# A change to a kernel

A Trainium2 kernel in Tile for eight cores. Each change is traced through the code before it is run; then its result is given, and at the end why.

## The inputs

From the reference program:

~~~python
kernel_name = 'mk_adj_preln_d2_adj_r2_bf4812'
~~~

The reference program's inputs, by name, type and shape, before any split over the cores:

~~~text
x: bfloat16 [8192, 128]
adj: bfloat16 [8192, 8192]
L0_gnn_h: bfloat16 [8192, 128]
L1_gnn_W_msg: bfloat16 [128, 128]
L1_gnn_b_msg: bfloat16 [128]
L1_gnn_W_ih: bfloat16 [384, 128]
L1_gnn_W_hh: bfloat16 [384, 128]
L1_gnn_b_ih: bfloat16 [384]
L1_gnn_b_hh: bfloat16 [384]
~~~

## The kernel

This version passes the check below.

~~~python
import random
from collections import Counter
from concourse import mybir
from concourse.replica_groups import get_cc_xor_peer_info
BF = mybir.dt.bfloat16
F32 = mybir.dt.float32
ACT = mybir.ActivationFunctionType
ALU = mybir.AluOpType
ENG = mybir.EngineType
CORES = ("core_a", "core_b", "hbm")
def input_shard_spec():
    return {"adj": (CORES, None), "x": (CORES, None), "L0_gnn_h": (CORES, None)}
def kernel(tc, ins, outs):
    nc = tc.nc
    adj, x, h = ins["adj"], ins["x"], ins["L0_gnn_h"]
    out = outs[0]
    def rows(ap):
        return ap.rearrange("(p t) f -> p (t f)", t=8)
    adj_v = adj.rearrange("(m b e) (R q k) -> b R e q m k", m=128, b=4, e=2, R=8, q=4)
    out_v = out.rearrange("(R p t) f -> p R (t f)", R=8, p=128, t=8)
    with (
        tc.sbuf_pool(name="big", bufs=1) as big,
        tc.sbuf_pool(name="land", bufs=6) as land,
        tc.sbuf_pool(name="const", bufs=1) as cp,
        tc.sbuf_pool(name="work", bufs=2) as wp,
        tc.sbuf_pool(name="gates", bufs=2) as gp,
        tc.psum_pool(name="psl1", bufs=1) as psl1,
        tc.psum_pool(name="psl0", bufs=2) as psl0,
        tc.psum_pool(name="psg", bufs=1) as psg,
        tc.psum_pool(name="pst", bufs=2) as pst,
    ):
        T = [big.tile([128, 32, 256], F32, name=f"T{b}") for b in range(4)]
        H0 = [big.tile([128, 8, 256], BF, name=f"H0_{k}") for k in range(4)]
        M1 = [big.tile([128, 8, 128], BF, name=f"M1_{t}") for t in range(8)]
        WHOLE = slice(0, 128)
        CUTS = [(WHOLE,), (slice(0, 64), slice(64, 128)), (slice(0, 96), slice(96, 128))]
        CUTS += [(slice(0, 64), slice(64, 96), slice(96, 128))]
        Y = [H0[b] for b in range(4)]
        xo = cp.tile([128, 8, 128], BF, name="xo")
        x_rows = rows(x)
        for k in range(2):
            nc.sync.dma_start(
                out=xo[:, 4 * k : 4 * k + 4, :].rearrange("p t f -> p (t f)"), in_=x_rows[:, 512 * k : 512 * k + 512]
            )
        ho = cp.tile([128, 8, 128], BF, name="ho")
        h0 = cp.tile([128, 8, 128], BF, name="h0")
        eps = cp.tile([128, 1], F32, name="eps")
        warm = cp.tile([128, 1], F32, name="warm")
        def stats(src, n, tag):
            st = wp.tile([128, n, 6], F32, name=f"st{tag}")
            mv = wp.tile([128, n, 2], F32, name=f"mv{tag}")
            for t in range(n):
                nc.vector.bn_stats(out=st[:, t, :], in_=src[:, t, :])
            for t in range(n):
                nc.vector.bn_aggr(out=mv[:, t, :], in_=st[:, t, :])
            return mv
        with (
            tc.collective(
                replica_groups=[list(range(8))], shared_outs=[t[:] for t in H0 + M1], sems=17
            ) as cc,
            tc.manual_schedule(engines={ENG.PE, ENG.DVE, ENG.Activation, ENG.Pool, ENG.SP}),
        ):
            def gather(k, dst, src):
                n = cc.remote_dma_broadcast_einops(dst, src, remote_sem=cc.sems[k], repeat="R p c -> S p R c")
                cc.wait_inc(cc.sems[k], n, acquire=[dst])
            def to_rank0(parts):
                count = Counter(k for k, *_ in parts)
                for arm in tc.SwitchCoreId([ENG.Pool, ENG.SP]):
                    me = arm.logical % 8
                    masks = [
                        get_cc_xor_peer_info(arm.logical - me + r, r, node_id_4=arm.node_id_4).peer_dma_mask
                        for r in range(8)
                    ]
                    peer = get_cc_xor_peer_info(arm.logical, me, node_id_4=arm.node_id_4)
                    waiting = []
                    for k, dst, ps, src, store in parts:
                        cc.remote_dma(
                            dst[ps, me, :], src, remote_sem=cc.sems[k], pid=peer.peer_pid,
                            routing_id=peer.peer_routing_id, dma_engine_mask=peer.peer_dma_mask,
                        )
                        waiting.append((dst[ps], store))
                        if me == 0 and len(waiting) == count[k]:
                            n = sum(bin(m).count("1") for m in masks) * count[k]
                            cc.wait_inc(cc.sems[k], n, acquire=[arrived for arrived, _ in waiting])
                            for arrived, store in waiting:
                                nc.sync.dma_start(out=store, in_=arrived)
                        if len(waiting) == count[k]:
                            waiting = []
            def load(k):
                t, R = divmod(k, 8)
                b, e = divmod(t, 2)
                A = land.tile([128, 4, 256], BF, name="A")
                nc.sync.dma_start(out=A[:], in_=adj_v[b, R, e])
                nc.vector.transpose(
                    out=T[b][:, 4 * R : 4 * R + 4, 128 * e : 128 * e + 128].rearrange("p c (r s) -> p s c r", s=4),
                    in_=A[:].rearrange("p s k -> p (s k)").bitcast(F32).rearrange("p (s r c) -> p s c r", s=4, c=4),
                )
            nc.vector.memset(eps[:], 1e-5)
            nc.vector.memset(warm[:], 1.0)
            nc.scalar.activation(warm[:], warm[:], ACT.Sqrt)
            def ln0_stats(k):
                mv = stats(xo[:, 2 * k : 2 * k + 2, :], 2, f"a{k}")
                sd = wp.tile([128, 2], F32, name=f"sd{k}")
                nc.scalar.activation(sd[:], mv[:, :, 1], ACT.Sqrt, bias=eps[:])
                return mv, sd
            def ln0_apply(k, mv, sd):
                rs = wp.tile([128, 2], F32, name=f"rs{k}")
                nc.vector.reciprocal(out=rs[:], in_=sd[:])
                hk = h0[:, 2 * k : 2 * k + 2, :]
                if k % 2 == 0:
                    for t in range(2):
                        nc.vector.tensor_scalar(
                            out=hk[:, t, :], in0=xo[:, 2 * k + t, :], scalar1=mv[:, t, 0:1], scalar2=rs[:, t : t + 1],
                            op0=ALU.subtract, op1=ALU.mult,
                        )
                    nc.vector.tensor_scalar_max(out=hk, in0=hk, scalar1=0.0)
                else:
                    nn = wp.tile([128, 2], F32, name=f"nn{k}")
                    nc.vector.scalar_tensor_tensor(
                        out=nn[:], in0=mv[:, :, 0], scalar=-1.0, in1=rs[:], op0=ALU.mult, op1=ALU.mult
                    )
                    for t in range(2):
                        nc.scalar.activation(
                            hk[:, t, :], xo[:, 2 * k + t, :], ACT.Relu, bias=nn[:, t : t + 1], scale=rs[:, t : t + 1]
                        )
                gather(k, H0[k][:], hk.rearrange("p t f -> p (t f)"))
            s0, s1 = ln0_stats(0), ln0_stats(1)
            ln0_apply(0, *s0)
            s2 = ln0_stats(2)
            ln0_apply(1, *s1)
            s3 = ln0_stats(3)
            ln0_apply(2, *s2)
            ln0_apply(3, *s3)
            nc.scalar.activation(warm[:], warm[:], ACT.Sigmoid)
            wn = cp.tile([128, 8, 128], BF, name="wn")
            wt = cp.tile([128, 8, 128], BF, name="wt")
            bias = cp.tile([128, 4], F32, name="bias")
            idf = cp.tile([128, 128], F32, name="idf")
            idb = cp.tile([128, 128], BF, name="idb")
            nc.gpsimd.memset(idf[:], 0.0)
            nc.gpsimd.affine_select(
                out=idf[:], in_=idf[:], compare_op=ALU.not_equal, fill=1.0, base=0,
                pattern=[[-1, 128]], channel_multiplier=1,
            )
            nc.gpsimd.memset(wn[:, 7, :], 0.0)
            HO = {8: (0, 256), 18: (256, 512), 37: (512, 1024)}
            def side_loads(k):
                if k == 5:
                    nc.sync.dma_start(out=wn[:, 0, :], in_=ins["L1_gnn_W_msg"][:, :])
                if k in HO:
                    lo, hi = HO[k]
                    nc.sync.dma_start(
                        out=ho[:].rearrange("p t f -> p (t f)")[:, lo:hi], in_=rows(h)[:, lo:hi]
                    )
                if k == 64:
                    for c in range(4):
                        for t, nm in ((1, "L1_gnn_W_ih"), (4, "L1_gnn_W_hh")):
                            nc.sync.dma_start(
                                out=wn[32 * c : 32 * c + 32, t : t + 3, :].rearrange("r t (a s) -> r (t a) s", s=32),
                                in_=ins[nm][:, 32 * c : 32 * c + 32].rearrange("(a r) s -> r a s", r=32),
                            )
                    nc.sync.dma_start(out=wn[0:3, 7, :], in_=ins["L1_gnn_b_ih"].rearrange("(o p) -> o p", o=3))
                    nc.sync.dma_start(out=wn[3:6, 7, :], in_=ins["L1_gnn_b_hh"].rearrange("(o p) -> o p", o=3))
                    nc.sync.dma_start(out=wn[6:7, 7, :], in_=ins["L1_gnn_b_msg"].rearrange("(o p) -> o p", o=1))
            wmT = wt[:, 0, :]
            wihT = [wt[:, 1 + i, :] for i in range(3)]
            whhT = [wt[:, 4 + i, :] for i in range(3)]
            bcol = cp.tile([128, 7], F32, name="bcol")
            b_r, b_z = bias[:, 0:1], bias[:, 1:2]
            b_in, b_hn, b_msg = bcol[:, 2:3], bcol[:, 5:6], bcol[:, 6:7]
            def weight_transposes(ts):
                for t in ts:
                    tp = pst.tile([128, 512], F32, name="tp")
                    tpb = tp[:].bitcast(BF)[:, 0:128]
                    nc.tensor.transpose(tpb, wn[:, t, :], idb[:])
                    if t < 7:
                        nc.scalar.copy(out=wt[:, t, :], in_=tpb)
                    else:
                        nc.scalar.copy(out=bcol[:], in_=tpb[:, 0:7])
                if 7 in ts:
                    nc.gpsimd.tensor_add(out=bias[:, 0:2], in0=bcol[:, 0:2], in1=bcol[:, 3:5])
            base = cp.tile([128, 8, 128], F32, name="base")
            x1 = base
            h1 = cp.tile([128, 8, 128], BF, name="h1")
            h1T = cp.tile([128, 8, 128], BF, name="h1T")
            acc1t = [psl1.tile([128, 512], F32, name=f"acc1_{b}") for b in range(2)]
            acc1 = [acc1t[b % 2][:, (b // 2) * 256 : (b // 2) * 256 + 256] for b in range(4)]
            def adjT(b, R, c, e):
                return T[b][:, 4 * R + c, :].bitcast(BF).rearrange("p (i e)->p i e", e=2)[:, :, e]
            def l0_mm(t, R, acc, js):
                b, e = divmod(t, 2)
                for j in js:
                    nc.tensor.matmul(
                        acc[:, 0:128], lhsT=adjT(b, R, j // 2, j % 2)[:, e * 128 : e * 128 + 128],
                        rhs=H0[j // 2][:, R, (j % 2) * 128 : (j % 2) * 128 + 128],
                        start=(R == 0 and j == 0), stop=(R == 7 and j == 7), skip_group_check=True,
                    )
            mhalf = cp.tile([128, 1], F32, name="mhalf")
            nc.gpsimd.memset(mhalf[:], -0.5)
            EARLY = (0,)
            unscaled, rstd, after_m = {}, {}, {}
            def post(t, acc):
                xt = x1[:, t, :]
                nc.vector.scalar_tensor_tensor(
                    out=xt, in0=acc[:, 0:128], scalar=0.9, in1=xt, op0=ALU.mult, op1=ALU.add
                )
                mv = stats(x1[:, t : t + 1, :], 1, "b")
                if t in EARLY:
                    hu = wp.tile([128, 128], BF, name="hu")
                    nc.vector.tensor_scalar(
                        out=hu[:], in0=xt, scalar1=mv[:, 0, 0:1], scalar2=0.0, op0=ALU.subtract, op1=ALU.max
                    )
                    unscaled[t] = hu
                rp = wp.tile([128, 1], F32, name="rp")
                ve = wp.tile([128, 1], F32, name="ve")
                nc.vector.tensor_scalar_add(out=ve[:], in0=mv[:, 0, 1:2], scalar1=1e-5)
                nc.gpsimd.tensor_tensor(out=rp[:], in0=ve[:], in1=mhalf[:], op=ALU.pow)
                nn = wp.tile([128, 1], F32, name="nn")
                nc.gpsimd.tensor_scalar(
                    out=nn[:], in0=rp[:], scalar1=mv[:, 0, 0:1], scalar2=-1.0, op0=ALU.mult, op1=ALU.mult
                )
                rstd[t] = rp
                later = [lambda: nc.scalar.activation(h1[:, t, :], xt, ACT.Relu, bias=nn[:], scale=rp[:])]
                if t in EARLY:
                    after_m[t] = later[0]
                else:
                    later[0]()
            def h_tr(src, dst):
                tp = pst.tile([128, 512], F32, name="tp")
                tpb = tp[:].bitcast(BF)[:, 0:128]
                nc.tensor.transpose(tpb, src, idb[:])
                nc.scalar.copy(out=dst, in_=tpb)
            def m_tr(t):
                if t in EARLY:
                    huT = wp.tile([128, 128], BF, name="huT")
                    h_tr(unscaled[t][:], huT[:])
                    unscaled[t] = huT
                else:
                    h1_tr(t)
            def h1_tr(t):
                h_tr(h1[:, t, :], h1T[:, t, :])
            def m_mm(t):
                mp = pst.tile([128, 512], F32, name="tp")
                hT = unscaled[t][:] if t in EARLY else h1T[:, t, :]
                nc.tensor.matmul(mp[:, 0:128], lhsT=hT, rhs=wmT, start=True, stop=True)
                m = wp.tile([128, 128], BF, name="m")
                if t in EARLY:
                    nc.scalar.mul(m[:], mp[:, 0:128], rstd[t][:])
                    after_m[t]()
                else:
                    nc.scalar.copy(out=m[:], in_=mp[:, 0:128])
                gather(4 + t, M1[t][:], m[:])
            opened = set()
            def l1_mm(t, b, es, half, ps=slice(0, 128), acc=None, key=None, last=False):
                c, e = divmod(t, 2)
                o = acc1_v[b][:, es, ps] if acc is None else acc
                key = b % 2 if key is None else key
                for R in range(4 * half, 4 * half + 4):
                    nc.tensor.matmul(
                        o, lhsT=M1[t][:, R, :], rhs=adjT(b, R, c, e).rearrange("k (e p) -> k e p", e=2)[:, es, ps],
                        start=(key not in opened), stop=(last and R == 4 * half + 3), skip_group_check=True,
                    )
                    opened.add(key)
            BOTH = slice(0, 2)
            acc1_v = [acc1[b].rearrange("f (e p) -> f e p", e=2) for b in range(4)]
            class Piece:
                def __init__(self, i, b, ps):
                    self.i, self.b, self.ps = i, b, ps
                    self.acc, self.bank = acc1_v[b][:, :, ps], b % 2
                    self.key = self.bank
                    if b == 3:
                        self.bank = i % 2
                        where = acc1[3] if self.bank else acc1[0]
                        self.acc = where[:, 0 : 2 * (ps.stop - ps.start)].rearrange("f (e p) -> f e p", e=2)
                        self.key = self.bank if i == 3 else f"piece {i}"
                    self.n = self.ps.stop - self.ps.start
                    self.hT = h1T[:, 2 * self.b : 2 * self.b + 2, self.ps]
                    self.zh, self.p1 = zhp[i % 2]
                def gate(self, nm, dt=F32):
                    return gp.tile([128, 2, 128], dt, name=nm)[:, :, self.ps]
                def last(self, half):
                    self.fill(7, BOTH, half, half == 1)
                def fill(self, t, es, half, last=False):
                    l1_mm(t, self.b, es, half, self.ps, self.acc[:, es, :], self.key, last)
                def relu(self):
                    self.msg = wp.tile([128, 2, self.n], BF, name=f"msg{self.n}")
                    nc.scalar.activation(self.msg[:], self.acc, ACT.Relu, bias=b_msg)
                def pre(self):
                    pool, names = (psg, ("ga", "gb")) if self.i % 2 == 0 else (psl0, ("acc0", "acc0"))
                    ga, gb = [pool.tile([128, 512], F32, name=nm) for nm in names]
                    n = self.n
                    self.g = g = [
                        gt[:, o : o + 2 * n].rearrange("f (e p) -> f e p", e=2)
                        for gt, o in ((ga, 0), (ga, 2 * n), (gb, 0), (gb, 2 * n))
                    ]
                    for k, first in ((0, True), (1, False), (3, True)):
                        nc.tensor.matmul(
                            g[k], lhsT=whhT[min(k, 2)], rhs=self.hT, start=first, stop=False, skip_group_check=True
                        )
                def gates(self):
                    for k in (0, 2, 1):
                        nc.tensor.matmul(
                            self.g[k], lhsT=wihT[k], rhs=self.msg[:], start=False, stop=True, skip_group_check=True
                        )
                def sig_r(self):
                    self.r = self.gate("gr")
                    nc.scalar.activation(self.r, self.g[0], ACT.Sigmoid, bias=b_r)
                def sig_z(self):
                    self.z = self.gate("gz", BF)
                    nc.scalar.activation(self.z, self.g[1], ACT.Sigmoid, bias=b_z)
                def rh(self):
                    self.n2 = self.gate("gn2")
                    nc.vector.scalar_tensor_tensor(
                        out=self.n2, in0=self.g[3], scalar=b_hn, in1=self.r, op0=ALU.add, op1=ALU.mult
                    )
                def add(self):
                    nc.vector.tensor_add(out=self.n2, in0=self.n2, in1=self.g[2])
                def tanh(self):
                    self.nn = self.gate("gnn", BF)
                    nc.scalar.activation(self.nn, self.n2, ACT.Tanh, bias=b_in)
                def zc(self):
                    self.c = self.gate("gzc", BF)
                    nc.vector.tensor_scalar(
                        out=self.c, in0=self.z, scalar1=-1.0, scalar2=1.0, op0=ALU.mult, op1=ALU.add
                    )
                def zhm(self):
                    nc.vector.tensor_mul(out=self.zh[:, :, self.ps], in0=self.z, in1=self.hT)
                def prod(self):
                    nc.vector.tensor_mul(out=self.p1[:, :, self.ps], in0=self.nn, in1=self.c)
                def total(self):
                    nc.vector.tensor_add(
                        out=self.p1[:, :, self.ps], in0=self.p1[:, :, self.ps], in1=self.zh[:, :, self.ps]
                    )
                def out_zh(self):
                    self.tp = pst.tile([128, 512], F32, name="tp")
                    self.back(self.zh, True, False)
                def out_p(self):
                    self.back(self.p1, False, True)
                def out_total(self):
                    self.tp = pst.tile([128, 512], F32, name="tp")
                    self.back(self.p1, True, True)
                def back(self, src, first, last):
                    for e in range(2):
                        nc.tensor.matmul(
                            self.tp[:, e * 128 : e * 128 + 128], lhsT=src[:, e, :], rhs=idb[:],
                            start=(first and e == 0), stop=last, skip_group_check=True,
                        )
                def send(self):
                    b, ps = self.b, self.ps
                    yb = cp.tile([128, 2, 128], BF, name=f"yb{self.i}")
                    nc.vector.tensor_add(
                        out=yb[ps], in0=self.tp[ps, 0:256].rearrange("p (t f) -> p t f", t=2),
                        in1=x1[ps, 2 * b : 2 * b + 2, :],
                    )
                    to_send.append((
                        12 + max(0, self.i - 1), Y[b], ps, yb[ps].rearrange("p t f -> p (t f)"), out_v[ps, :, 256 * b : 256 * b + 256]
                    ))
            to_send = []
            zhp = [[cp.tile([128, 2, 128], BF, name=f"{nm}{k}") for nm in ("zh", "p1")] for k in range(2)]
            for pair in zhp:
                for z in pair:
                    nc.gpsimd.memset(z[:], 0.0)
            ahead = list(range(64))
            def load_to(k):
                while ahead and ahead[0] <= k:
                    side_loads(ahead[0])
                    load(ahead.pop(0))
                    if not ahead:
                        side_loads(64)
            LEAD = [1, 2, 2, 3, 3, 3, 3, 3]
            UNIT = 0.53
            units = [(t, i, half) for i in range(8) for t in range(7) for half in range(2)]
            now, ready = 12.0, {}
            def arrive(k):
                late = 0.2 * (k >= 18) + 0.4 * (k >= 37) + 0.73 * max(0, (k - 2) // 8 - 1)
                return 24.6 + 0.794 * (k - 7) + late
            def fill_unit():
                for u in units:
                    t, i, half = u
                    if i < 6 and ready.get(t, 1e9) <= now and arrive(8 * i + 4 * half + 3) <= now:
                        units.remove(u)
                        l1_mm(t, i // 2, slice(i % 2, i % 2 + 1), half)
                        return True
                return False
            load_to(2)
            nc.gpsimd.tensor_copy(out=idb[:], in_=idf[:])
            load_to(4)
            accs, pending = {}, []
            def run_pending():
                nonlocal now
                for p in list(pending):
                    if p[0] <= now:
                        pending.remove(p)
                        p[1](*p[2:])
                        now += 0.07
            HEAD = 6
            for t in range(8):
                acc = psl0.tile([128, 512], F32, name="acc0")
                if t == 0:
                    load_to(HEAD)
                    for q in range(4):
                        for R in range(HEAD):
                            l0_mm(0, R, acc, (2 * q, 2 * q + 1))
                            now += 0.14
                    weight_transposes([0])
                    now = max(now, arrive(HEAD))
                for R in range(8):
                    if t == 0 and R < HEAD:
                        continue
                    k = 8 * t + R
                    load_to(k + LEAD[t])
                    while now < arrive(k):
                        run_pending()
                        if fill_unit():
                            now += UNIT / 2
                        else:
                            now += 0.1
                    for j in (0, 4):
                        run_pending()
                        l0_mm(t, R, acc, range(j, j + 4))
                        now += UNIT / 2
                    if R == 5 + 2 * (t == 0):
                        nc.gpsimd.tensor_scalar_mul(out=base[:, t, :], in0=ho[:, t, :], scalar1=0.1)
                        nc.gpsimd.tensor_add(out=base[:, t, :], in0=base[:, t, :], in1=xo[:, t, :])
                post(t, acc)
                start = max(now + 0.2, arrive(min(63, 8 * t + 7 + LEAD[t])))
                if t in EARLY:
                    pending.append((start + 1.3, m_tr, t))
                    pending.append((start + 1.9, m_mm, t))
                    pending.append((start + 3.5, h1_tr, t))
                    ready[t] = start + 5.2
                else:
                    pending.append((start + 2.65, m_tr, t))
                    pending.append((start + 3.3, m_mm, t))
                    ready[t] = start + (7.2 if t < 7 else 6.3)
            weights_at, weights_done = now + 6.0, False
            while now < ready[7]:
                run_pending()
                if not weights_done and weights_at <= now:
                    for t in (1, 4):
                        nc.vector.transpose(
                            out=wt[:, t : t + 3, :].rearrange("p t f -> p (t f)"),
                            in_=wn[:, t : t + 3, :].rearrange("p t f -> p (t f)"),
                        )
                    weight_transposes([7])
                    weights_done = True
                    now += 0.07
                if fill_unit():
                    now += UNIT / 2
                else:
                    now += 0.1
            for p in pending:
                p[1](*p[2:])
            LAT = {
                "PE": {"PE": 0.0, "ACT": 0.2, "DVE": 0.2},
                "ACT": {"PE": 0.175, "ACT": 0.13, "DVE": 0.155},
                "DVE": {"PE": 0.17, "ACT": 0.13, "DVE": 0.13},
            }
            def plan(cut, on_dve):
                pieces = [(b, WHOLE) for b in range(3)] + [(3, ps) for ps in cut]
                ops, done = [], {}
                def op(eng, dur, fn, *deps, bank=None, filler=False, behind=()):
                    ops.append((eng, dur, fn, deps, behind, bank, i, filler))
                    return len(ops) - 1
                for i, (b, ps) in enumerate(pieces):
                    P = Piece(i, b, ps)
                    n = P.n
                    f = n / 128
                    bank = P.bank
                    after = [done[i - 1 - (i > 3), "relu"]] if i > 3 else []
                    fill = []
                    for t in range(7):
                        for half in range(2):
                            es = [slice(e, e + 1) for e in range(2) if (t, 2 * b + e, half) in units]
                            if b == 3:
                                assert len(es) == 2
                                es = [BOTH]
                            for e in es:
                                fill.append(op(
                                    "PE", 0.265 * f * (e.stop - e.start), lambda P=P, args=(t, e, half): P.fill(*args),
                                    *after, bank=bank, filler=True,
                                ))
                    last0 = op("PE", 0.53 * f, lambda P=P: P.last(0), *fill, bank=bank)
                    last1 = op("PE", 0.53 * f, lambda P=P: P.last(1), last0, bank=bank)
                    free = [done[i - 2, "prod"], done[i - 2, "send"]] if i > 1 else []
                    pre = op("PE", 0.4 * f, P.pre, *free)
                    relu = done[i, "relu"] = op("ACT", 0.15 + 0.2 * f, P.relu, last1, *free, bank=bank)
                    gates = op("PE", 0.4 * f, P.gates, relu, pre)
                    r = op("ACT", 0.15 + 0.2 * f, P.sig_r, gates)
                    rh = op("DVE", 0.13 + 0.27 * f, P.rh, r)
                    z = op("ACT", 0.15 + 0.2 * f, P.sig_z, gates, r)
                    add = op("DVE", 0.07 + 0.27 * f, P.add, rh)
                    tanh = op("ACT", 0.19 + 0.2 * f, P.tanh, add)
                    zc = op("DVE", 0.07 + 0.07 * f, P.zc, z)
                    zhm = op("DVE", 0.07 + 0.135 * f, P.zhm, z)
                    prod = done[i, "prod"] = op("DVE", 0.07 + 0.135 * f, P.prod, tanh, zc)
                    if i < on_dve:
                        prod = done[i, "prod"] = op("DVE", 0.07 + 0.135 * f, P.total, prod, zhm)
                        o = op("PE", 0.14, P.out_total, prod, *free)
                    else:
                        ozh = op("PE", 0.14, P.out_zh, zhm, *free, behind=(prod,))
                        o = op("PE", 0.14, P.out_p, prod, ozh)
                    done[i, "send"] = op("DVE", 0.34, P.send, o)
                return ops, {done[i, "send"]: (ps.stop - ps.start) / 128 for i, (b, ps) in enumerate(pieces)}
            def schedule(ops, sends, bias):
                order, finish, clock, banks = [], {}, {"PE": 0.0, "ACT": 0.0, "DVE": 0.0}, {}
                left = list(range(len(ops)))
                while left:
                    best = None
                    for k in left:
                        eng, dur, fn, deps, behind, bank, i, filler = ops[k]
                        if any(d not in finish for d in (*deps, *behind)):
                            continue
                        est = max([clock[eng]] + [finish[d] + LAT[ops[d][0]][eng] for d in deps])
                        for other in ("PE", "ACT"):
                            if bank is not None and other != eng and (bank, other) in banks:
                                est = max(est, banks[bank, other] + LAT[other][eng])
                        key = (est + bias[k], filler, i, k)
                        if best is None or key < best[0]:
                            best = (key, est, k)
                    _, est, k = best
                    eng, dur, fn, deps, behind, bank, i, filler = ops[k]
                    clock[eng] = finish[k] = est + dur
                    if bank is not None:
                        banks[bank, eng] = finish[k]
                    left.remove(k)
                    order.append(k)
                issue = end = 0.0
                for k in sends:
                    part = sends[k]
                    issue = max(issue + 0.42, finish[k] + 1.08 + part)
                    end = max(end, issue + 1.03) + 1.456 * part
                return end, order
            plans = []
            for cut in CUTS:
                for on_dve in range(3, 4 + len(cut)):
                    ops, sends = plan(cut, on_dve)
                    for last in (0.0, 0.1, 0.2, 0.3):
                        bias = [-last * (i == len(sends) - 1 and not filler) for *_, i, filler in ops]
                        end, order = schedule(ops, sends, bias)
                        plans.append((end, len(plans), ops, sends, bias, order))
            rng = random.Random(1)
            for _, _, ops, sends, bias, _ in sorted(plans, key=lambda q: q[:2])[:4]:
                top = None
                for trial in range(200):
                    new = list(bias)
                    for k in rng.sample(range(len(ops)), rng.randint(1, 4)) if trial else ():
                        new[k] = rng.choice((0.0, rng.uniform(-0.5, 1.0)))
                    end, order = schedule(ops, sends, new)
                    if top is None or end <= top:
                        top, bias = end, new
                        plans.append((end, len(plans), ops, sends, bias, order))
            _, _, ops, _, _, order = min(plans, key=lambda q: q[:2])
            for k in order:
                ops[k][2]()
            to_rank0(to_send)
~~~

## The check

Each version is built for the chip and then run in the instruction-level simulator with its race detector on. The run must end, and the outputs must be finite and agree with the reference within bounds. A version can fail by a data race, a semaphore race, a deadlock, NaN or inf, wrong values, a read of memory that it has not written, or a refusal by the build. The simulator fills memory that was never written with NaN and refuses most reads of bytes that still belong to an earlier tile. Tile gives a tile its slot at its first write; tiles of one tag take their slots in the order in which the code first writes them, while other ready work may be reordered; a deadlock over slots is found when the kernel is built.

## Change 1, to the kernel above

~~~diff
--- before.py
+++ after.py
@@ -143,7 +143,7 @@
                 pattern=[[-1, 128]], channel_multiplier=1,
             )
             nc.gpsimd.memset(wn[:, 7, :], 0.0)
-            HO = {8: (0, 256), 18: (256, 512), 37: (512, 1024)}
+            HO = {8: (0, 256), 25: (256, 512), 37: (512, 1024)}
             def side_loads(k):
                 if k == 5:
                     nc.sync.dma_start(out=wn[:, 0, :], in_=ins["L1_gnn_W_msg"][:, :])
@@ -372,7 +372,7 @@
             units = [(t, i, half) for i in range(8) for t in range(7) for half in range(2)]
             now, ready = 12.0, {}
             def arrive(k):
-                late = 0.2 * (k >= 18) + 0.4 * (k >= 37) + 0.73 * max(0, (k - 2) // 8 - 1)
+                late = 0.2 * (k >= 25) + 0.4 * (k >= 37) + 0.73 * max(0, (k - 2) // 8 - 1)
                 return 24.6 + 0.794 * (k - 7) + late
             def fill_unit():
                 for u in units:
~~~

### Trace

1. Hunk 1 changes the key of one entry in `HO`: the DMA that writes `ho` columns 256 to 511 is traced at `side_loads(25)` instead of `side_loads(18)`. `ho` is [128, 8, 128] bf16 in `cp`, so those columns are `ho[:, 2, :]` and `ho[:, 3, :]`. Hunk 2 changes `arrive(k)`, a Python model of time: for k = 18 to 24 the term 0.2 goes. It touches no buffer directly, only the order in which `run_pending` and `fill_unit` emit work. No shape, bank, semaphore count or tag changes.

2. Who writes and reads `ho`? The only writers are the three DMAs in `side_loads`, `out=ho[:].rearrange("p t f -> p (t f)")[:, lo:hi]`. No memset covers it. The only reader is `nc.gpsimd.tensor_scalar_mul(out=base[:, t, :], in0=ho[:, t, :], scalar1=0.1)`, under `if R == 5 + 2 * (t == 0)`.

3. When is each DMA traced? `load_to(k)` pops `ahead` while `ahead[0] <= k` and calls `side_loads(ahead[0])` first. In the main loop it is called as `load_to(k + LEAD[t])` with k = 8t + R and `LEAD = [1, 2, 2, 3, ...]`.

4. First trips. For t = 0 the read is at R = 7, k = 7, after `load_to(8)`, so `side_loads(8)` has been traced and columns 0 to 255 are written. For t = 1 the read is at R = 5, k = 13, after `load_to(15)`; columns 128 to 255 came with the same DMA. Both are covered.

5. Trip t = 2. The read is at R = 5, k = 21, after `load_to(21 + 2)`, so `ahead` has been popped through 23. With the old key 18 the DMA was already traced, since 18 <= 23. With key 25 it is not: `side_loads(25)` needs k + 2 >= 25, which is k = 23, R = 7, two trips later. Can another path call it sooner? The other calls are `load_to(2)`, `load_to(4)` and `load_to(HEAD)` with HEAD = 6, all before this. `fill_unit` and `run_pending` issue no loads. So the multiplication reads `ho[:, 2, :]` before any instruction in program order has written it.

6. Could the machine still run the DMA first? Dependencies are recorded from the traced order: the read comes first and the DMA later, so the edge between them is write-after-read, and it makes the DMA wait for the Pool read, not the reverse. Also, the block is under `tc.manual_schedule` with Pool and SP among its engines. The read therefore finds bytes never written. `cp` has bufs=1 and `ho` was given its slot by its first write, the DMA of columns 0 to 255; columns 256 to 383 remain unwritten and hold the simulator's NaN fill.

7. What follows from it? `base[:, 2, :]` would be NaN, `x1 = base` carries it into `post(2, acc)`, its statistics, `h1`, the gathered `M1[2]` and finally the output. The NaN is the consequence; the origin is the read itself.

8. Remaining trips. For t = 3 the read is at k = 29 after `load_to(32)`, so key 25 is covered. For t = 4 it is at k = 37 after `load_to(40)`, and key 37 covers columns 512 to 1023. Only t = 2 is exposed.

9. Does the `arrive` change itself expose anything? `arrive(21)` goes from 24.6 + 11.116 + 0.2 + 0.73 = 36.646 to 36.446. Emission of pending work may move by a step or two. `fill_unit` still asks `arrive(8 * i + 4 * half + 3) <= now`; the clock is held near `arrive(k)` while loads lead by at least one chunk, so the `T` blocks it reads are traced. `ready[t]` lies beyond the times of `m_tr` and `m_mm`, so `M1[t]` is gathered before use. Nothing there fails.

10. Weighing: one fault, certain on every schedule because it lies in the traced order. The Pool read of `ho[:, 2, :]` at t = 2, R = 5 precedes its only writer. It should be met as a read of never-written memory, with NaN downstream as the next most likely label.

Verdict before the run: it reads memory that it has not written, or goes out of bounds (chance of passing: 3 in 100).

### Result

The version read memory that it had not written, or went out of bounds.

~~~text
concourse.bass_interp.WorkerFailure: Worker process crashed during simulation: 1 (exit code 1), 2 (exit code 1), 3 (exit code 1), 4 (exit code 1), 5 (exit code 1), 6 (exit code 1), 7 (exit code 1), 8 (exit code 1)
Worker 1 raised RuntimeError: Attempt to read data for sbuf tensor ho_140 (id: 23) accessed memory that's uninitialized
(The other workers' errors are in this exception's `raised`, and on stderr.)
~~~

## Trying a fix

Step 5 found it: the unwritten `ho_140` is the tile `ho`, read in `ho[:, 2, :]` at k = 21. A repair must trace key 25 first; reading at R = 7, after `load_to(25)`, keeps both changed lines, whereas lowering the key would give back the delay.

~~~diff
--- before.py
+++ after.py
@@ -420,5 +420,5 @@
                         l0_mm(t, R, acc, range(j, j + 4))
                         now += UNIT / 2
-                    if R == 5 + 2 * (t == 0):
+                    if R == 5 + 2 * (t in (0, 2)):
                         nc.gpsimd.tensor_scalar_mul(out=base[:, t, :], in0=ho[:, t, :], scalar1=0.1)
                         nc.gpsimd.tensor_add(out=base[:, t, :], in0=base[:, t, :], in1=xo[:, t, :])
~~~

For t = 2 the Pool pair now follows `load_to(25)`, whose `side_loads(25)` writes columns 256 to 511, so the dependency becomes read-after-write. It still precedes `post(2, acc)`, the first reader of `base[:, 2, :]`. The other tiles keep their places, t = 3 reading after `load_to(32)`. The new risk is only that Pool work moves behind pending sends; every wait still points backward in the traced order, so no cycle arises and no slot or count changes. Chance of passing: 95 in 100.

The patched version passed the check.

The pass confirms that tracing the read behind `load_to(25)` cures the fault; the patched version was not run on a chip. "lowering the key would give back the delay" is too strong: key 23, reached by `load_to(23)`, would keep five of its seven steps. The patch instead gives up the Pool pair's head start of two values of R before `post(2, acc)`. The try calls `post(2, acc)` the first reader of `base[:, 2, :]`; it is the first after the Pool pair, whose own `tensor_add` already reads those bytes. The `arrive` hunk was not tested alone.

## Why change 1 failed

The deciding rule is that of Tile's tracked dependencies: outside a run-time loop, they make a write traced later wait for a read, never feed it. With the old key 18, `load_to(18)` at k = 16 had already traced the DMA of columns 256 to 511; that protected the first kernel.

A chip would be harmed too: the code's order makes Pool scale whatever SBUF held, and `base` carries it into the output (not run).

The trace in hindsight. The forecast was right, and step 5 decided it. Recounts agree: t = 0 reads after `load_to(8)`, t = 1 after `load_to(15)`, t = 3 after `load_to(32)`, t = 4 after `load_to(40)`, and `arrive(21)` falls from 36.646 to 36.446. The result settles the doubt in step 6 whether the DMA might run first. Step 9's view that the `arrive` change is harmless could not be settled by the failing run, which stopped at `ho`; the patched version keeps that change and passed, which bears the view out for this version. Its claim that the `T` blocks are traced in time was argued from the clock model, not counted for each unit.

To carry over. When a load is retimed by its key in a lookahead schedule, compute for each consumer the highest key traced before its read (here 8t + R + `LEAD[t]`) and check that the new key does not exceed it.
